# A change to a kernel

A Trainium2 kernel in raw Bass for eight cores. Each change is traced through the code before it is run; then its result is given, and at the end why.

## The inputs

From the reference program:

~~~python
kernel_name = 'mk_recurrent_d1_jaxref_1024_1282f0'
~~~

The reference program's inputs, by name, type and shape, before any split over the cores:

~~~text
L0_attn_hidden: float32 [16, 2048, 1024]
L0_attn_norm1_w: float32 [1024]
L0_attn_norm2_w: float32 [1024]
L0_attn_g_wq: float32 [1024, 1024]
L0_attn_g_kv_down: float32 [1024, 256]
L0_attn_g_k_up: float32 [256, 256]
L0_attn_g_v_up: float32 [256, 256]
L0_attn_g_wo: float32 [1024, 1024]
L0_attn_l_wq: float32 [1024, 1024]
L0_attn_l_wk: float32 [1024, 256]
L0_attn_l_wv: float32 [1024, 256]
L0_attn_l_wo: float32 [1024, 1024]
L0_ffn_W_fc: float32 [4096, 1024]
L0_ffn_b_fc: float32 [4096]
L0_ffn_A_fc: float32 [16, 1024]
L0_ffn_B_fc: float32 [4096, 16]
L0_ffn_W_proj: float32 [1024, 4096]
L0_ffn_b_proj: float32 [1024]
L0_ffn_A_proj: float32 [16, 4096]
L0_ffn_B_proj: float32 [1024, 16]
~~~

## The kernel

This version passes the check below. Parts that the changes do not touch are left out, as marked.

~~~python
import math
import numpy as np
import concourse.bass as bass
import concourse.mybir as mybir
from concourse.bass_utils import run_bass_kernel_spmd
F32 = mybir.dt.float32
F16 = mybir.dt.float16
BF16 = mybir.dt.bfloat16
I32 = mybir.dt.int32
AF = mybir.ActivationFunctionType
ALU = mybir.AluOpType
AXX = mybir.AxisListType.X
D = 1024
LAT = 256
T = 2048
NSEQ = 2
F = 4096
PI = math.pi
TWO_PI = 2.0 * math.pi
EPS_LN = 1e-5
EPS_RMS = 1e-6
BASES = (1000000.0, 10000.0)
MAGIC = 12582912.0
ACT_COMBO_SET = 6
ACT_TRIG_SET = 9
ACT_GELU_SET = 10
ACT_SILU_SET = 18
CALLS = [(0, 0), (1, 0), (0, 1), (1, 1)]
UNITS = [(s, a, sp) for s, a in CALLS for sp in range(4)]
# ... lines 30 to 46 left out
CORES = list(range(-1, 17))
EMPTY = {-1: 64, 16: 24}
STEPS = {c: 8 * len(steps(*UNITS[c][1:])) if 0 <= c < 16 else 0 for c in CORES}
PACE = {c: 3 if STEPS[c] == 24 else 1 for c in CORES}
TICKS = {c: STEPS[c] * PACE[c] or EMPTY[c] for c in CORES}
T0, N0 = {}, {}
_t = _n = 0
for _c in CORES:
    T0[_c], N0[_c] = _t, _n
    _t += TICKS[_c]
    _n += STEPS[_c]
T_END, N_STEPS = _t + 12, _n
STEP, TICK = [], []
for _c in range(16):
    _bl = steps(*UNITS[_c][1:])
    for _p in range(8):
        for _i, (_parts, _tri) in enumerate(_bl):
            TICK.append(T0[_c] + PACE[_c] * (len(STEP) - N0[_c]))
            STEP.append((_c, _p, _parts, _tri, _i == 0, _i == len(_bl) - 1))
STEP_AT = {_t: _n for _n, _t in enumerate(TICK)}
MASKS = [0]
for _s in STEP:
    MASKS.append(MASKS[-1] + (1 if _s[3] else 0))
PAIR_END = [_n for _n, _s in enumerate(STEP) if _s[5]]
def width(n):
    parts = STEP[n][2]
    return min(p[1] for p in parts), max(p[2] for p in parts)
LAG, HOLD = {1: 3, 3: 6}, {1: 4, 3: 7}
V_TICK, VALUES = [], {}
for _n, _s in enumerate(STEP):
    _t = TICK[_n] + LAG[PACE[_s[0]]]
    if _n > 0:
        _t = max(_t, V_TICK[-1] + (HOLD[PACE[_s[0]]] if _s[4] else 0))
    while len(VALUES.get(_t, [])) >= 2:
        _t += 1
    V_TICK.append(_t)
    VALUES.setdefault(_t, []).append(_n)
N_PT = 8
N_Q = 64
QUANT = {7: 10, 8: 5, 9: 6, 10: 7, 11: 6, 12: 7, 13: 6, 14: 6, 15: 11}
CHUNKS = {-1: [(0, _c) for _c in range(8)], 0: [(0, _c) for _c in range(8, 12)],
          1: [(0, _c) for _c in range(12, 16)], 2: [(1, _c) for _c in range(8)],
          3: [(1, _c) for _c in range(8, 16)]}
def piece_cost(kind, u):
    if kind in ("lat", "q", "o"):
        return [512] * 8
    if kind == "kv":
        return [256] * (4 if UNITS[u][1] == 0 else 16)
    if kind == "kt":
        return [128] * 2
    if kind in ("sc1", "sc2"):
        return [128]
    return [128] * 8
def project_pieces(u):
    lat = [("lat", u, lc) for lc in range(2)] if UNITS[u][1] == 0 else []
    tiles = [[("q", u, t, 0), ("q", u, t, 1), ("kv", u, t)] for t in range(4)]
    turns = [[("qt", u, t), ("kt", u, t)] for t in range(4)]
    return lat, tiles, turns
def pieces(c):
    o = [[("o", c - 1, t, 0), ("o", c - 1, t, 1)] for t in range(4)] if c >= 1 else [[], [], [], []]
    z = [[("st", c - 1, t)] for t in range(4)] if c >= 1 and UNITS[c - 1][1] == 0 else [[], [], [], []]
    turn = [[("xt", s, k)] for s, k in CHUNKS.get(c, [])]
    if c + 1 > 15:
        seq = o[0] + o[1] + o[2] + o[3]
    else:
        lat, p, x = project_pieces(c + 1)
        if c == -1:
            return (turn[0] + turn[1] + turn[2] + turn[3] + lat + p[0] + turn[4] + p[1] + x[0] + turn[5] + p[2]
                    + x[1] + turn[6] + p[3] + x[2] + turn[7] + x[3])
        if c == 7:
            seq = (o[0] + o[1] + z[0] + o[2] + z[1] + o[3] + z[2] + lat + p[0] + z[3] + p[1] + x[0] + p[2] + x[1]
                   + p[3] + x[2] + x[3])
        elif c == 8:
            seq = (p[0] + o[0] + o[1] + z[0] + o[2] + z[1] + o[3] + z[2] + p[1] + x[0] + z[3] + p[2] + x[1] + p[3]
                   + x[2] + x[3])
        else:
            seq = (lat + p[0] + o[0] + p[1] + x[0] + z[0] + o[1] + p[2] + x[1] + z[1] + o[2] + p[3] + x[2] + z[2]
                   + o[3] + x[3] + z[3])
    extra, lead, tail = turn, 0, len(seq) // 4 if turn else 0
    if c == 7:
        seq = [("sc1", 0), ("sc1", 1)] + seq[:4] + [("sc2", 0), ("sc2", 1)] + seq[4:]
        extra, lead = [[("lt", j)] for j in range(5)], len(seq) // 3
    if c in QUANT:
        q0 = sum(QUANT[k] for k in QUANT if k < c)
        extra = extra + [[("cor", q0 + i, 0), ("cor", q0 + i, 1)] for i in range(QUANT[c])]
    out, done = [], 0
    for i, pc in enumerate(seq):
        out.append(pc)
        while done < len(extra) and (done + 1) * (len(seq) - lead - tail) <= (i + 1 - lead) * len(extra):
            out += extra[done]
            done += 1
    return out
FOUR = (-1, 0, 4) + tuple(range(8, 17))
SLOT, FIRST, DONE = {}, {}, {}
FILL, LATEST = {}, {}
AFTER_STEPS, AFTER_PIECES = {}, {}
EMIT = {}
X_TICK = {}
for _c in CORES:
    FILL[_c] = pieces(_c)
    _costs = [(pc, piece_cost(pc[0], pc[1])) for pc in FILL[_c]]
    _total = sum(sum(k) for _, k in _costs)
    _room = TICKS[_c] - (5 if TICKS[_c] > 32 else 8)
    _spent, _tick = 0, T0[_c]
    for pc, ks in _costs:
        _bank = min((6, 7, 2, 3) if _c in FOUR else (6, 7), key=lambda b: LATEST[b][1] if b in LATEST else -1)
        _before = LATEST[_bank][0] if _bank in LATEST else None
        SLOT[pc] = (_bank, SLOT[_before][1] + 1 if _before else 0)
        LATEST[_bank] = (pc, len(SLOT))
        if _bank < 4 and _c > 0 and _c - 1 not in FOUR and (_c, _bank) not in AFTER_STEPS.values():
            AFTER_STEPS[pc] = (_c, _bank)
        early = T0[_c]
        if pc[0] in ("qt", "kt"):
            early = DONE[("kv",) + pc[1:]] + 7
        elif pc[0] == "o":
            early = V_TICK[N0[_c] - 1 if _c < 16 else N_STEPS - 1] + 4
        elif pc[0] == "st":
            early = DONE[("o",) + pc[1:] + (1,)] + 3
        elif pc[0] == "xt" and _c == -1:
            early = 7 + 3 * pc[2] + (8 if pc[2] > 3 else 0)
        elif pc[0] == "sc2":
            early = DONE[("sc1", pc[1])] + 3
        elif pc[0] == "lt":
            early = T0[7] + 34
        elif pc[0] == "cor" and pc[2] == 0 and pc[1] > 0:
            early = DONE[("cor", pc[1] - 1, 1)] + 4
        elif pc == ("cor", 0, 0):
            early = T0[7] + 82
        if pc[0] in ("lat", "q") and pc[1] not in X_TICK:
            _u, (_s, _a, _sp) = pc[1], UNITS[pc[1]]
            if _a == 0:
                X_TICK[_u] = max(DONE[("xt", _s, 4 * _sp + 3)] + 3, DONE[("kv", _u - 2, 3)] + 1 if _u > 1 else 0)
            else:
                X_TICK[_u] = T0[_u - 2] + 4
            early = max(early, X_TICK[_u] + 3)
        if _before:
            early = max(early, DONE[_before] + 1)
        for k in ks:
            while _tick < early or (_c >= 0 and _spent > (_tick - T0[_c] + 1) * _total / _room):
                _tick += 1
            FIRST.setdefault(pc, _tick)
            EMIT.setdefault(_tick, []).append(pc)
            _spent += k
        DONE[pc] = _tick
    if _c in FOUR and _c + 1 not in FOUR and _c < 16:
        AFTER_PIECES[N0[_c + 1] + 1 - N0[_c + 1] % 2] = [LATEST[b][0] for b in (2, 3)]
def fbank(pc):
    return SLOT[pc][0]
def fsem(pc):
    return (6, 7, 2, 3).index(SLOT[pc][0])
def fcount(pc):
    return SLOT[pc][1]
def score_pair(n):
    return n % 2 if STEP[n][0] not in FOUR else 0
AGENDA = {e: {} for e in ("DVE", "ACT", "POOL", "SP")}
def at(engine, tick, *item):
    AGENDA[engine].setdefault(tick, []).append(item)
for _P, _e in enumerate(PAIR_END):
    _t = V_TICK[_e]
    at("ACT", _t, "ln", _P)
    at("ACT", _t, "ex", _P)
    at("DVE", _t + 2, "mul", _P)
for _n, _s in enumerate(STEP):
    if _s[3]:
        at("POOL", TICK[_n] + 1, "mask", _n)
_last = -3
for _k in [k for c in sorted(CHUNKS) for k in CHUNKS[c]]:
    _t = max(_last + 3, FIRST[("xt",) + _k] - 7)
    _last = _t
    at("SP", _t if _k[1] > 3 or _k[0] else 0, "x_load", *_k)
    at("DVE", _t + 2, "ln_a", *_k)
    at("ACT", _t + 3, "ln_r", *_k)
    at("DVE", _t + 5, "ln_b", *_k)
    at("ACT", _t + 6, "ln_q", *_k)
    at("SP", _t + 6, "xn_store", *_k)
    assert FIRST[("xt",) + _k] >= _t + 5
W1_TICK = DONE[("xt", 0, 3)] + 1
for _k in range(11):
    at("ACT" if _k < 8 else "DVE", W1_TICK, "w1", _k)
at("DVE", W1_TICK, "table", 0)
for _k in range(2):
    at("ACT", DONE[("q", 0, 0, 1)] + 1, "sines", _k)
at("POOL", T0[0], "wo1")
N_W2 = 16
for _i in range(N_W2):
    _t = T0[3] + 7 * _i
    at("SP", _t, "w2_load", _i)
    at("DVE", _t + 3, "w2", _i)
    at("SP", _t + 4, "w2_store", _i)
_m0, _m1 = T0[4] + 8, T0[7] - 8
for _i in range(64):
    _t = _m0 + (_m1 - _m0) * _i // 64
    at("SP", _t, "mx_load", _i)
    at("DVE", _t + 1, "mx", _i)
N_LORA = 7
for _i in range(N_LORA):
    _t = T0[7] + 8 + 10 * _i
    at("SP", _t, "l_load", _i)
    at("DVE", _t + 5, "l_cast", _i)
at("SP", T0[7], "wq2")
for _i in range(4):
    at("SP", T0[15] + 2 + 8 * _i, "f_load", _i)
at("POOL", DONE[("o", 7, 3, 1)] + 1, "wo2")
for _i in range(N_Q):
    _t = FIRST[("cor", _i, 0)]
    at("SP", max(_t - 11, DONE[("lt", 4)] + 2), "q_load", _i)
    at("ACT", _t - 6, "q_round", _i)
    at("POOL", _t - 5, "q_int", _i, 0)
    at("POOL", _t - 4, "q_int", _i, 1)
    at("SP", DONE[("cor", _i, 1)] + 2, "q_store", _i)
for _u in range(1, 16):
    at("SP", X_TICK[_u], "x_turn", _u)
def by_scalar(pc):
    kind, u = pc[:2]
    if kind == "xt":
        return u == 0 and 4 <= pc[2] < 12
    return kind in ("lat", "cor") or (kind == "q" and u < 2) or (kind in ("kv", "qt", "kt") and u == 0)
for pc in SLOT:
    _d = DONE[pc]
    if by_scalar(pc):
        at("ACT", _d + 1, *pc)
    if pc[0] in ("lat", "cor"):
        pass
    elif pc[0] in ("q", "qt", "kt", "lt", "sc1", "sc2"):
        if not by_scalar(pc):
            at("DVE", _d + 1, *pc)
    elif pc[0] in ("xt", "st"):
        if not by_scalar(pc):
            at("DVE", _d + 1, *pc)
        at("SP", _d + 2, "turn_store", *pc)
    elif pc[0] == "kv":
        if not by_scalar(pc):
            at("DVE", _d + 1, *pc)
        at("DVE", _d + 1, "norm_a", *pc[1:])
        at("ACT", _d + 2, "norm_r", *pc[1:])
        at("DVE", _d + 3, "norm_b", *pc[1:])
        at("DVE", _d + 4, "turn", *pc[1:])
        at("DVE", _d + 5, "rope", *pc[1:])
    elif pc[0] == "o":
        at("DVE", _d + 1, *pc)
        if pc[3] == 0:
            at("SP", max(FIRST[pc] - 6, T0[pc[1]] + 5), "ld", pc[1], pc[2])
        else:
            if UNITS[pc[1]][1] == 0:
                at("ACT", _d + 2, "r2", pc[1], pc[2])
            at("SP", _d + 2, "st", pc[1], pc[2])
URGENT = {"mul": 1, "ln": 1, "ex": 1, "mask": 1, "ln_a": 2}
def agenda(engine, tick):
    return sorted(AGENDA[engine].get(tick, []), key=lambda it: URGENT.get(it[0], 0 if it in SLOT else 3))
class Count:
    def __init__(self, sem):
        self.sem, self.n = sem, 0
    def up(self, ins):
        ins.then_inc(self.sem, 1)
        self.n += 1
def build_program():
    nc = bass.Bass("TRN2", target_bir_lowering=False)
    def inp(name, shape):
        return nc.dram_tensor(name, shape, F32, kind="ExternalInput").ap()
    x = inp("x", [NSEQ, T, D])
    n1w, n2w = inp("norm1_w", [D]), inp("norm2_w", [D])
    g_wq, g_kvd = inp("g_wq", [D, D]), inp("g_kv_down", [D, LAT])
    g_kup, g_vup, g_wo = inp("g_k_up", [LAT, LAT]), inp("g_v_up", [LAT, LAT]), inp("g_wo", [D, D])
    l_wq, l_wk = inp("l_wq", [D, D]), inp("l_wk", [D, LAT])
    l_wv, l_wo = inp("l_wv", [D, LAT]), inp("l_wo", [D, D])
    W_fc, b_fc = inp("W_fc", [F, D]), inp("b_fc", [F])
    A_fc, B_fc = inp("A_fc", [16, D]), inp("B_fc", [F, 16])
    W_pj, b_pj = inp("W_proj", [D, F]), inp("b_proj", [D])
    A_pj, B_pj = inp("A_proj", [16, F]), inp("B_proj", [D, 16])
    out = nc.dram_tensor("out", [NSEQ, T, D], F32, kind="ExternalOutput").ap()
    def scratch(name, shape):
        return nc.dram_tensor(name, shape, BF16, kind="Internal").ap()
    xnd = scratch("xnd", [NSEQ * T, D])
    s1d = scratch("s1d", [NSEQ * T, D])
    sdd = scratch("sdd", [NSEQ * T, D])
    xnT, s1T = scratch("xnT", [32, 128, 1024]), scratch("s1T", [32, 128, 1024])
    wqT = scratch("wqT", [64, 128, 1024])
    w2d = scratch("w2d", [D, 1536])
    NCOL = 106368
    arena = nc.alloc_sbuf_tensor("arena", [128, NCOL], BF16)
    top = [0]
    def take(ncols, dtype=BF16, rows=(0, 128), dims=None):
        off = top[0]
        top[0] = off + ncols
        assert top[0] <= NCOL, top[0]
        ap = arena[rows[0]:rows[1], off:off + ncols]
        if dtype != BF16:
            ap = ap.bitcast(dtype)
        if dims is not None:
            kw = {f"f{i}": d for i, d in enumerate(dims)}
            ap = ap.rearrange(f"p ({' '.join(kw)}) -> p {' '.join(kw)}", **kw)
        return ap
    id_bf, id_f16, id_f32, ones_bf = take(128), take(128, F16), take(256, F32), take(64)
    ones_f32 = take(256, F32, rows=(0, 1))
    epsc, lncol, scl = take(16, F32), take(64, F32), take(16, F32)
    lnst = [take(16, F32) for _ in range(2)]
    P0 = top[0]
    w_off = top[0]
    wkv = take(4096)
    kvd = wkv[:, 0:2048].rearrange("p (k n) -> p k n", k=8)
    kup = wkv[:, 2048:2560].rearrange("p (k n) -> p k n", k=2)
    vup = wkv[:, 2560:3072].rearrange("p (k n) -> p k n", k=2)
    wk2 = wkv[:, 0:2048].rearrange("p (k n) -> p k n", k=8)
# ... lines 350 to 366 left out
    ptb = [take(1024, dims=(2, 512)) for _ in range(N_PT)]
    rec = take(1024, F32)
    qk = [take(1280, F16) for _ in range(2)]
    qkn, qks = take(1280, F16), take(1280, F16)
# ... lines 371 to 422 left out
    ps = nc.alloc_psum_tensor("ps", [128, 4096], F32)
    ps16 = ps[:].bitcast(F16)
    psbf = ps[:].bitcast(BF16)
    def bank(i):
        return ps[:, 512 * i:512 * (i + 1)]
    def sem(name):
        return nc.alloc_semaphore(name=name)
    def sems(name, n):
        return [nc.alloc_semaphore(name=f"{name}{i}") for i in range(n)]
    ones_set, pool_const, dve_const, n12_in = sem("ones_set"), sem("pool_const"), sem("dve_const"), sem("n12_in")
    freq_set, freq_ps, inv_set, tred_set, sin_set = (
        sem("freq_set"), sem("freq_ps"), sem("inv_set"), sems("tred_set", 2), sem("sin_set"))
    dve_seq, act_seq, pool_seq = sem("dve_seq"), sem("act_seq"), sem("pool_seq")
    w1_in, w1_set, kvw_set, wo1_in, wo2_in = sems("w1_in", 3), sem("w1_set"), sem("kvw_set"), sem("wo1_in"), sem("wo2_in")
    w2_in, w2_set, w2_st, wq2_in = sem("w2_in"), sem("w2_set"), sem("w2_st"), sem("wq2_in")
# ... lines 438 to 447 left out
    cos_set = sem("cos_set")
    qk_ps, exp_set, msk_set, pv_ps = sem("qk_ps"), sem("exp_set"), sem("msk_set"), sem("pv_ps")
    rec_set, mul_set = sem("rec_set"), sem("mul_set")
    ld_in, s_st, r2_ss, r2_set = sems("ld_in", 2), sems("s_st", 2), sem("r2_ss"), sem("r2_set")
    fx_in, wfc_in, wpj_in, b_in = sems("fx_in", 2), sems("wfc_in", 4), sems("wpj_in", 2), sem("b_in")
# ... lines 453 to 455 left out
    N_POOL, N_DVE = 5, 5
    N_PAIR = len(PAIR_END)
    def load_table(s, set_id):
        s.add_instruction(mybir.InstLoadActFuncSet(
            name=nc.get_next_instruction_name(), act_func_set_id=set_id, ins=[], outs=[]))
    def tile(u, t):
        s, a, sp = UNITS[u]
        return 4 * u + t, s, 4 * sp + t, 16 * s + 4 * sp + t
    turns = [pc for pc in SLOT if pc[0] in ("xt", "st")]
    def turn_no(pc):
        return turns.index(pc)
    def chunk(m):
        if m in (2, 3):
            return x_more[m - 2], m, 1
        return xb[m % 2], m % 2, (1 if m < 2 else m // 2)
    def normed(m):
        return xt_more[m - 2] if m in (2, 3) else xt[m % 2]
    def turned_in(pc):
        return xnf[0][:, pc[2]] if pc[0] == "xt" and pc[1] == 0 and pc[2] < 4 else tT[turn_no(pc) % 2]
# ... lines 475 to 488 left out
    def w_rows(w, k):
        return w[128 * k:128 * (k + 1), :]
    def quant_tile(w, i):
        if i < 32:
            return w[0][128 * i:128 * (i + 1), :]
        j = i - 32
        return w[1][128 * (j // 4):128 * (j // 4 + 1), 1024 * (j % 4):1024 * (j % 4 + 1)]
    def pe_program(t):
        def free(pc):
            if fcount(pc) > 0:
                t.wait_ge(fl_ev[fsem(pc)], fcount(pc))
            if pc in AFTER_STEPS:
                t.wait_ge(exp_set, N0[AFTER_STEPS[pc][0]])
        def full(pc, i):
            i.then_inc(fl_ps[fsem(pc)], 1)
        def input_in(u):
            if u == 0:
                for k in range(4):
                    pc = ("xt", 0, k)
                    t.wait_ge(fl_ev[fsem(pc)], fcount(pc) + 1)
            else:
                t.wait_ge(xnf_in[u % 2], 16 * ((u + 1) // 2))
        def lat(pc):
            _, u, lc = pc
            if lc == 0:
# ... lines 514 to 517 left out
            for k in range(8):
                i = t.matmul(bank(fbank(pc)), kvd[:, k, 128 * lc:128 * (lc + 1)], xnf[u % 2][:, :, k, :],
                             start=(k == 0), stop=(k == 7))
                if k == 7:
                    full(pc, i)
                yield
        def query(pc):
# ... lines 525 to 532 left out
            for k in range(8):
                i = t.matmul(bank(fbank(pc)), xnf[u % 2][:, tci, k, :],
                             wq[:, k, 512 * half:512 * (half + 1)], start=(k == 0), stop=(k == 7))
                if k == 7:
                    full(pc, i)
                yield
        def keyval(pc):
            _, u, tci = pc
            cols = slice(128 * tci, 128 * (tci + 1))
            free(pc)
            b = bank(fbank(pc))
            if UNITS[u][1] == 0:
                for lc in range(2):
                    t.wait_ge(fl_ev[fsem(("lat", u, lc))], fcount(("lat", u, lc)) + 1)
                for j, w in enumerate((kup, vup)):
                    for lc in range(2):
# ... lines 549 to 575 left out
        def project_out(pc):
            _, u, tci, half = pc
            if tci == 0 and half == 0:
                t.wait_ge(mul_set, 8 * (u + 1))
                if u == 0:
                    t.wait_ge(wo1_in, 16 * 4)
# ... lines 582 to 584 left out
            for k in range(8):
                i = t.matmul(bank(fbank(pc)), attn_m[u % 2][:, k, 128 * tci:128 * (tci + 1)],
                             wo[:, k, 512 * half:512 * (half + 1)], start=(k == 0), stop=(k == 7))
                if k == 7:
                    full(pc, i)
                yield
        def lora_turn(pc):
            j = pc[1]
            c0 = 1024 * fbank(pc)
            t.wait_ge(l_set, 1 if j < 4 else 2)
            free(pc)
            for k in range(8):
                i = t.transpose(psbf[0:16, c0 + 128 * k:c0 + 128 * (k + 1)],
                                lstg[:, 16 * (8 * j + k):16 * (8 * j + k + 1)], id_bf)
                if k == 7:
                    full(pc, i)
                yield
        def scale(pc):
            kind, wi = pc
            b = bank(fbank(pc))
            if kind == "sc1":
                t.wait_ge(mx_set, 32 * (wi + 1))
# ... lines 607 to 614 left out
        def correct(pc):
# ... lines 616 to 623 left out
            free(pc)
            b = bank(fbank(pc))
            for j in range(4):
                k = 4 * half + j
# ... lines 628 to 643 left out
        def turn_rows(pc):
# ... lines 645 to 654 left out
            for k in range(8):
# ... lines 656 to 658 left out
                yield
        kinds = {"lat": lat, "q": query, "kv": keyval, "qt": turned, "kt": turned, "o": project_out,
                 "lt": lora_turn, "sc1": scale, "sc2": scale, "cor": correct,
                 "xt": turn_rows, "st": turn_rows}
        def spare(c):
            for pc in FILL[c]:
                for _ in kinds[pc[0]](pc):
                    yield
        def scores(n):
            u, p, parts, tri, first, last = STEP[n]
            if n == N0[u]:
                last = {}
                for pc in [(kind, u, tci) for tci in range(4) for kind in ("kv", "qt", "kt")]:
                    last[fsem(pc)] = max(last.get(fsem(pc), 0), fcount(pc) + 1)
                for b in last:
# ... lines 674 to 679 left out
            for kc, s0, s1, q0 in parts:
                for h in range(2):
                    i = t.matmul(bank(2 * score_pair(n) + h)[:, s0:s1],
                                 k1f[u // 4 % 2][64 * h:64 * h + 64, p // 4, 128 * kc:128 * (kc + 1)],
                                 q1f[u % 2][64 * h:64 * h + 64, p, q0:q0 + s1 - s0], start=True, stop=True)
            i.then_inc(qk_ps, 1)
        def values(n):
# ... lines 687 to 691 left out
            if first and 8 * u + p > 0:
                t.wait_ge(mul_set, 8 * u + p)
            for j, (kc, s0, s1, q0) in enumerate(parts):
                for h in range(2):
                    t.matmul(bank(4)[64 * h:64 * h + 64, q0:q0 + s1 - s0],
                             vb[u // 4 % 2][:, kc, p // 4, 64 * h:64 * h + 64], ptb[n % N_PT][:, h, s0:s1],
                             start=(first and j == 0), stop=(last and j == len(parts) - 1))
# ... lines 699 to 702 left out
            for j, (s0, s1, q0) in enumerate(sums):
                for h in range(2):
                    i = t.matmul(bank(5)[64 * h:64 * h + 64, q0:q0 + s1 - s0], ones_bf, ptb[n % N_PT][:, h, s0:s1],
                                 start=(first and j == 0), stop=(last and j == len(sums) - 1))
            i.then_inc(pv_ps, 1)
        t.wait_ge(freq_set, 2)
        t.wait_ge(dve_const, N_DVE)
        t.matmul(bank(0)[:, 0:64], ones_f32, frow[0:1, 32:96], start=True, stop=True).then_inc(freq_ps, 1)
        t.wait_ge(pool_const, N_POOL)
        for c in CORES:
            work = spare(c)
            for tick in range(T0[c], T0[c] + TICKS[c]):
                for m in VALUES.get(tick, []):
                    values(m)
                if tick in STEP_AT:
                    scores(STEP_AT[tick])
                for _ in EMIT.get(tick, []):
                    next(work)
            for _ in work:
                raise AssertionError("work left over")
        for sp in range(8):
            t.wait_ge(fx_in[sp % 2], 16 * (sp // 2 + 1))
            for fk in range(32):
                n = 32 * sp + fk
                if sp == 0 and fk % 8 == 0:
                    t.wait_ge(wfc_in[fk // 8], 16)
                if sp == 0 and fk == 0:
                    t.wait_ge(mul_set, N_PAIR)
                    for b in LATEST:
                        t.wait_ge(fl_ev[fsem(LATEST[b][0])], fcount(LATEST[b][0]) + 1)
                if n >= 4:
                    t.wait_ge(gl_set, n - 3)
                for k in range(8):
                    i = t.matmul(bank(fk % 4), wfcT[:, fk, k, :], fx[sp % 2][:, :, k, :],
                                 start=(k == 0), stop=(k == 7))
                i.then_inc(fc_ps, 1)
            for tci in range(4):
                for half in range(2):
                    n = 8 * sp + 2 * tci + half
                    if n >= 4:
                        t.wait_ge(pj_ev, n - 3)
                    for fk in range(32):
                        if sp == 0 and tci == 0 and fk == 0:
                            t.wait_ge(wpj_in[half], 16)
                        if tci == 0 and half == 0 and (fk == 0 or fk >= 28):
                            t.wait_ge(gl_set, 32 * sp + max(fk + 1, 28))
                        i = t.matmul(bank(4 + n % 4), h2[:, fk, 128 * tci:128 * (tci + 1)],
                                     wpjT[:, 4 * half:4 * half + 4, fk // 8, fk % 8, :], start=(fk == 0), stop=(fk == 31))
                    i.then_inc(pj_ps, 1)
    def act_program(s_):
        seq = Count(act_seq)
        def rsqrt(src, tmp, dst, n, eps, done):
            seq.up(s_.activation(tmp, src, AF.Ln, scale=1.0 / n, bias=eps))
            s_.wait_ge(act_seq, seq.n)
            s_.activation(dst, tmp, AF.Exp, scale=-0.5).then_inc(done, 1)
        def exponent(n):
            q0, q1 = width(n)
            j = score_pair(n)
            s_.wait_ge(qk_ps, n + 1)
            if n >= N_PT:
                s_.wait_ge(pv_ps, n - N_PT + 1)
            s_.activation(ptb[n % N_PT][:, :, q0:q1],
                          ps[:, 1024 * j:1024 * (j + 1)].rearrange("p (h q) -> p h q", h=2)[:, :, q0:q1],
                          AF.Exp, scale=0.125).then_inc(exp_set, 1)
        def item(kind, *arg):
            if kind == "ln":
                P = arg[0]
                s_.wait_ge(pv_ps, PAIR_END[P] + 1)
                if P > 0:
                    s_.wait_ge(mul_set, P)
                seq.up(s_.activation(rec, bank(5), AF.Ln))
            elif kind == "ex":
                s_.wait_ge(act_seq, seq.n)
                s_.activation(rec, rec, AF.Exp, scale=-1.0).then_inc(rec_set, 1)
            elif kind == "lat":
                u, lc = arg
                pc = ("lat", u, lc)
                b = fsem(pc)
                s_.wait_ge(fl_ps[b], fcount(pc) + 1)
                if lc == 0 and u > 0:
                    last = ("kv", u - 1, 3)
                    s_.wait_ge(fl_ps[fsem(last)], fcount(last) + 1)
                s_.activation(latf[:, lc, :], bank(fbank(pc)), AF.Copy).then_inc(fl_ev[b], 1)
            elif kind in ("q", "kv"):
                n, s, c, m = tile(arg[0], arg[1])
                pc = (kind,) + arg
                b = fsem(pc)
                src = bank(fbank(pc))
                rcol = r1b[:, m:m + 1]
                s_.wait_ge(fl_ps[b], fcount(pc) + 1)
                s_.wait_ge(r1_set, m + 1)
                if kind == "q":
                    if n >= 2:
                        s_.wait_ge(nrm_set, n - 1)
                    s_.activation(qk[n % 2][:, 512 * arg[2]:512 * (arg[2] + 1)], src, AF.Copy,
                                  scale=rcol).then_inc(fl_ev[b], 1)
                else:
                    if arg[1] == 0:
                        for j in range(2):
                            s_.wait_ge(xn_st[j], 32)
                    s_.activation(qk[n % 2][:, 1024:1280], src[:, 0:256], AF.Copy, scale=rcol)
                    s_.activation(vb[0][:, c], src[:, 256:512].rearrange("p (a x) -> p a x", a=2), AF.Copy,
                                  scale=rcol).then_inc(fl_ev[b], 1)
            elif kind == "xt":
                pc = (kind,) + arg
                b = fsem(pc)
                c0 = 1024 * fbank(pc)
                j = turn_no(pc)
                s_.wait_ge(fl_ps[b], fcount(pc) + 1)
                if j >= 6:
                    s_.wait_ge(tT_st[j % 2], 16 * (j // 2))
                s_.activation(turned_in(pc), psbf[:, c0:c0 + 1024].rearrange("p (k q) -> p k q", k=8),
                              AF.Copy).then_inc(fl_ev[b], 1)
            elif kind in ("qt", "kt"):
                u, t_ = arg
                pc = (kind, u, t_)
                b = fsem(pc)
                c0 = 1024 * fbank(pc)
                s_.wait_ge(fl_ps[b], fcount(pc) + 1)
                if kind == "qt":
                    s_.activation(q1f[0][:, :, 128 * t_:128 * (t_ + 1)],
                                  ps16[:, c0:c0 + 1024].rearrange("p (a q) -> p a q", a=8), AF.Copy).then_inc(fl_ev[b], 1)
                else:
                    s_.activation(k1f[0][:, :, 128 * t_:128 * (t_ + 1)],
                                  ps16[:, c0:c0 + 256].rearrange("p (a q) -> p a q", a=2), AF.Copy).then_inc(fl_ev[b], 1)
            elif kind == "norm_r":
                n = 4 * arg[0] + arg[1]
                s_.wait_ge(ss_set, n + 1)
                if n >= 2:
                    s_.wait_ge(nrm_set, n - 1)
                rsqrt(lnc[n % 2][:, 0:20], lnc[n % 2][:, 0:20], lnr[n % 2], 64, epsc[:, 1:2], rs_set)
# ... lines 834 to 847 left out
            elif kind == "w1":
# ... lines 849 to 855 left out
                for a in range(2):
                    for b in range(2):
                        i = s_.activation(dst6[:, a, :, b], src6[:, a, b].transpose([0, 1, 3, 2]), AF.Copy,
                                          scale=n12[:, k:k + 1])
                i.then_inc(w1_set, 1)
            elif kind == "sines":
                b, = arg
                if b == 0:
                    load_table(s_, ACT_TRIG_SET)
                s_.wait_ge(tred_set[b], 1)
                sines, cosines = [red.rearrange("p (a i) -> p a i", a=16) for red in tabs[b][3]]
                s_.activation(tab[b][1][:, :, 0, :], sines, AF.Sin, scale=-1.0)
                s_.activation(tab[b][1][:, :, 1, :], sines, AF.Sin).then_inc(sin_set, 1)
                s_.wait_ge(tred_set[b], 2)
                s_.activation(tab[b][0], cosines, AF.Sin).then_inc(sin_set, 1)
                if b == 1:
                    load_table(s_, ACT_COMBO_SET)
            elif kind == "q_round":
# ... lines 874 to 876 left out
                if i == 0:
                    s_.wait_ge(scl_set, 2)
                s_.activation(qwi[i % 2], qwi[i % 2], AF.Identity, scale=scl[:, 2 * wi + 1:2 * wi + 2],
                              bias=epsc[:, 2:3]).then_inc(qy_set, 1)
            elif kind == "cor":
# ... lines 882 to 886 left out
                if half == 0 and i >= 2:
                    s_.wait_ge(qw_st[i % 2], 16 * (i // 2))
                s_.activation(qw_o[i % 2][:, 512 * half:512 * (half + 1)], bank(fbank(pc)), AF.Copy,
                              scale=scl[:, 2 * wi:2 * wi + 1]).then_inc(fl_ev[b], 1)
            else:
                raise AssertionError(kind)
# ... lines 893 to 895 left out
        for b in range(2):
            s_.activation(frow[0:1, 32 * (b + 1):32 * (b + 2)], frow[0:1, 0:32], AF.Exp,
                          scale=-math.log(BASES[b]) / 32.0).then_inc(freq_set, 1)
        s_.wait_ge(x_in[1], 16)
        for j in range(2):
# ... lines 901 to 917 left out
        last = ("o", 15, 3, 1)
        s_.wait_ge(mul_set, N_PAIR)
        s_.wait_ge(fl_ps[fsem(last)], fcount(last) + 1)
        for sp in range(8):
            load_table(s_, ACT_GELU_SET)
            for fk in range(32):
                n = 32 * sp + fk
                s_.wait_ge(fc_ps, n + 1)
                if fk == 0 and sp > 0:
                    s_.wait_ge(pj_ps, 8 * sp)
                s_.activation(h2[:, fk, :], bank(fk % 4), AF.Gelu, bias=bfc[:, fk:fk + 1]).then_inc(gl_set, 1)
            load_table(s_, ACT_SILU_SET)
            for tci in range(4):
# ... lines 931 to 933 left out
    def dve_program(v):
        seq = Count(dve_seq)
        def follow(ins):
            seq.up(ins)
            v.wait_ge(dve_seq, seq.n)
        def rope_angles():
            v.wait_ge(inv_set, 1)
            v.wait_ge(pool_const, N_POOL)
            angles(v, 0, follow)
        squares = []
        def squares_free(sem_, value):
            if squares:
                v.wait_ge(*squares.pop())
            squares.append((sem_, value))
        def permuted(dst, src, col):
            src6 = src.rearrange("p (a b c d e) -> p a b c d e", a=2, b=2, c=4, d=32, e=2)
            dst6 = dst.rearrange("p (a c b e d) -> p a c b e d", a=2, c=4, b=2, e=2, d=32)
            for a in range(2):
                for b in range(2):
                    i = v.tensor_scalar(dst6[:, a, :, b], src6[:, a, b].transpose([0, 1, 3, 2]), col, None, ALU.mult)
            return i
        def halves(ap):
            return ap.rearrange("p (h i two) -> p h two i", two=2, i=32)
        def heads(ap):
            return ap.rearrange("p (h two i) -> p h two i", two=2, i=32)
# ... lines 959 to 963 left out
                    i = v.tensor_scalar(kvd[:, j, :], st_d[:, j, :], n12[:, j:j + 1], None, ALU.mult)
                i.then_inc(kvw_set, 1)
            elif k == 9:
                for j in range(2):
                    i = v.tensor_copy(kup[:, j, :].rearrange("p (h two i) -> p h two i", two=2, i=32),
                                      halves(st_k[:, j, :]))
                i.then_inc(kvw_set, 1)
            else:
                v.tensor_copy(vup, st_v).then_inc(kvw_set, 1)
        def w2(i):
            k = i % 8
            v.wait_ge(w2_in, 16 * (i + 1) if i < 8 else 16 * (8 + 2 * (i - 7)))
            if i > 0:
                v.wait_ge(w2_st, 16 * i)
            col = n12[:, 8 + k:9 + k]
            if i < 8:
                permuted(wst, wtmp, col).then_inc(w2_set, 1)
            else:
                v.tensor_scalar(wst[:, 0:256].rearrange("p (h two i) -> p h two i", two=2, i=32),
                                halves(wtmp[:, 0:256]), col, None, ALU.mult)
                v.tensor_scalar(wst[:, 256:512], wtmp[:, 256:512], col, None, ALU.mult).then_inc(w2_set, 1)
        def maximum(i):
            b, wi = i % 2, i // 32
            v.wait_ge(mx_in[b], 16 * (i // 2 + 1))
            v.tensor_reduce(lncol[:, 20 + b:21 + b], mxb[b], AXX, ALU.max,
                            apply_absolute_value=True).then_inc(mx_free, 1)
            v.wait_ge(mx_free, i + 1)
            mx = lncol[:, 16 + wi:17 + wi]
            if i % 32 == 0:
                v.tensor_copy(mx, lncol[:, 20 + b:21 + b]).then_inc(mx_set, 1)
            else:
                v.wait_ge(mx_set, i)
                v.tensor_tensor(mx, mx, lncol[:, 20 + b:21 + b], ALU.max).then_inc(mx_set, 1)
        def l_cast(i):
            v.wait_ge(l_in, 16 * (i + 1))
            if i == 0:
                v.wait_ge(w2_st, 16 * N_W2)
                v.tensor_copy(lstg[:, 0:512], ltmp[:, 0:512]).then_inc(l_set, 1)
            elif i == 1:
                v.tensor_copy(lstg[:, 512:640], ltmp[:, 0:128]).then_inc(l_set, 1)
            elif i == 2:
                v.wait_ge(scl_set, 2)
                v.tensor_scalar(a_fc, ltmp[0:16, :], scl[0:16, 1:2], 2.0, ALU.mult, ALU.mult).then_inc(l_set, 1)
            else:
                v.tensor_scalar(a_pj[:, 1024 * (i - 3):1024 * (i - 2)], ltmp[32:48, :], scl[32:48, 3:4], 2.0,
                                ALU.mult, ALU.mult).then_inc(l_set, 1)
        def item(kind, *arg):
            pc = (kind,) + arg
            if pc in SLOT:
                b = fsem(pc)
                v.wait_ge(fl_ps[b], fcount(pc) + 1)
                src = bank(fbank(pc))
                c0 = 1024 * fbank(pc)
            if kind == "mul":
                P = arg[0]
                u, pr = P // 8, P % 8
                v.wait_ge(rec_set, P + 1)
                if u >= 2 and pr == 0:
                    old = ("o", u - 2, 3, 1)
                    v.wait_ge(fl_ps[fsem(old)], fcount(old) + 1)
                v.tensor_tensor(attn_m[u % 2][:, pr, :], bank(4), rec, ALU.mult).then_inc(mul_set, 1)
            elif kind in ("q", "kv"):
                n, s, c, m = tile(arg[0], arg[1])
                a = UNITS[arg[0]][1]
                rcol = (r1b if a == 0 else r2b)[:, m:m + 1]
                if kind == "kv" and arg[0] == 1:
                    v.wait_ge(r1_set, m + 1)
                if kind == "q":
                    if arg[2] == 0:
                        v.wait_ge(r1_set if a == 0 else r2_set, m + 1)
                    v.tensor_scalar(qk[n % 2][:, 512 * arg[2]:512 * (arg[2] + 1)], src, rcol, None,
                                    ALU.mult).then_inc(fl_ev[b], 1)
                else:
                    u = arg[0]
                    v.tensor_scalar(qk[n % 2][:, 1024:1280], src[:, 0:256], rcol, None, ALU.mult)
                    if u >= 8 and u % 4 == 0 and arg[1] == 0:
                        v.wait_ge(pv_ps, N0[u - 4])
                    v.tensor_scalar(vb[u // 4 % 2][:, c], src[:, 256:512].rearrange("p (a x) -> p a x", a=2), rcol,
                                    None, ALU.mult).then_inc(fl_ev[b], 1)
            elif kind == "norm_a":
                n = 4 * arg[0] + arg[1]
                kv = ("kv",) + arg
                v.wait_ge(fl_ev[fsem(kv)], fcount(kv) + 1)
                for half in range(2):
                    q = ("q",) + arg + (half,)
                    if by_scalar(q):
                        v.wait_ge(fl_ev[fsem(q)], fcount(q) + 1)
                squares_free(ss_set, n + 1)
                follow(v.tensor_tensor(sqj[:, 0:1280], qk[n % 2], qk[n % 2], ALU.mult))
                v.tensor_reduce(lnc[n % 2][:, 0:20], sqj[:, 0:1280].rearrange("p (h i) -> p h i", i=64), AXX,
                                ALU.add).then_inc(ss_set, 1)
            elif kind == "norm_b":
                n, s, c, m = tile(*arg)
                a = UNITS[arg[0]][1]
                v.wait_ge(rs_set, n + 1)
                if n > 0:
                    v.wait_ge(trn_set, n)
                    v.wait_ge(cos_set, n)
                v.tensor_tensor(qkn.rearrange("p (h i) -> p h i", i=64), qk[n % 2].rearrange("p (h i) -> p h i", i=64),
                                lnr[n % 2].unsqueeze(2).broadcast_to([128, 20, 64]), ALU.mult).then_inc(nrm_set, 1)
            elif kind == "turn":
                n, s, c, m = tile(*arg)
                a = UNITS[arg[0]][1]
                v.wait_ge(nrm_set, n + 1)
                if n > 0:
                    v.wait_ge(rope_set, n)
                else:
                    v.wait_ge(sin_set, 4)
                src2 = qkn.rearrange("p (h two i) -> p h two i", two=2, i=32)
                dst2 = qks.rearrange("p (h two i) -> p h two i", two=2, i=32)
                for x_ in range(2):
                    sinb = tab[a][1][:, c, x_, :].unsqueeze(1).broadcast_to([128, 20, 32])
                    i = v.tensor_tensor(dst2[:, :, x_, :], src2[:, :, 1 - x_, :], sinb, ALU.mult)
# ... lines 1077 to 1101 left out
            elif kind == "o":
# ... lines 1103 to 1114 left out
                if half == 1 and UNITS[u][1] == 0:
# ... lines 1116 to 1119 left out
                    v.scalar_tensor_tensor(sqj[:, 0:1024], s1b[n % 2], 1.0, s1b[n % 2], ALU.bypass, ALU.mult,
                                           accum_out=lncol[:, 6 + m % 2:7 + m % 2]).then_inc(r2_ss, 1)
            elif kind == "ln_a":
                m = 16 * arg[0] + arg[1]
                st = lnst[m % 2]
# ... lines 1125 to 1185 left out
        v.wait_ge(freq_ps, 1)
        v.tensor_copy(invb, bank(0)[:, 0:64]).then_inc(inv_set, 1)
        for tick in range(T_END):
            for it in agenda("DVE", tick):
                item(*it)
        v.wait_ge(b_in, 32)
# ... lines 1192 to 1194 left out
        for n in range(32):
# ... lines 1196 to 1198 left out
            for half in range(2):
                m = 2 * n + half
                cols = slice(512 * half, 512 * (half + 1))
                v.wait_ge(pj_ps, m + 1)
                v.scalar_tensor_tensor(gbuf[b][:, cols], bank(4 + m % 4), 1.0, bpj[:, cols], ALU.bypass,
                                       ALU.add).then_inc(pj_ev, 1)
            v.wait_ge(si_set, n + 1)
# ... lines 1206 to 1210 left out
    def pool_program(p):
        def wo_load(w, done):
            for gp in range(2):
                for h in range(2):
                    r0 = 512 * gp + 256 * h
                    p.dma_start(out=wo[64 * h:64 * h + 64, 4 * gp:4 * gp + 4, :],
                                in_=w[r0:r0 + 256, :].rearrange("(k r) n -> r k n", k=4)).then_inc(done, 16)
        def item(kind, *arg):
            if kind == "mask":
                n = arg[0]
                tri = STEP[n][3]
                p.wait_ge(exp_set, n + 1)
                for j, (which, col) in enumerate(tri):
                    ap = ptb[n % N_PT][:, :, col:col + 128]
                    if which == "c":
                        i = p.affine_select(out=ap, in_=ap, pattern=[[0, 2], [1, 128]], compare_op=ALU.is_ge, fill=0.0,
                                            base=0, channel_multiplier=-1)
                    else:
                        i = p.affine_select(out=ap, in_=ap, pattern=[[0, 2], [-1, 128]], compare_op=ALU.is_ge,
                                            fill=0.0, base=-1, channel_multiplier=1)
                i.then_inc(msk_set, 1)
            elif kind == "q_int":
                i, half = arg
                p.wait_ge(qy_set, i + 1)
                if i > 1:
                    old = ("cor", i - 2, half)
                    p.wait_ge(fl_ps[fsem(old)], fcount(old) + 1)
                cols = slice(512 * half, 512 * (half + 1))
                p.tensor_scalar(qw_i[i % 2][:, cols], qwi[i % 2][:, cols], MAGIC, None, ALU.subtract).then_inc(qi_set, 1)
            elif kind == "wo1":
                p.wait_ge(sin_set, 4)
                p.wait_ge(xn_set, 4)
                wo_load(g_wo, wo1_in)
            elif kind == "wo2":
                old = ("o", 7, 3, 1)
                p.wait_ge(fl_ps[fsem(old)], fcount(old) + 1)
                wo_load(l_wo, wo2_in)
            else:
                raise AssertionError(kind)
# ... lines 1250 to 1260 left out
        p.wait_ge(inv_set, 1)
        seq = Count(pool_seq)
        def follow(ins):
            seq.up(ins)
            p.wait_ge(pool_seq, seq.n)
        angles(p, 1, follow)
        for tick in range(T_END):
            for it in agenda("POOL", tick):
                item(*it)
        for n in range(34):
            if n < 32:
                b = n % 2
                s, c = n // 16, n % 16
                if n == 0:
                    for st in range(2):
                        p.wait_ge(s_st[st], 16 * 32)
                        p.wait_ge(qw_st[st], 16 * 32)
                    p.wait_ge(mul_set, N_PAIR)
                if n >= 2:
                    p.wait_ge(y_set, n - 1)
# ... lines 1281 to 1288 left out
    def sp_program(q):
        def fx_load(sp):
            if sp >= 2:
                q.wait_ge(fc_ps, 32 * (sp - 1))
            q.dma_start(out=fx[sp % 2].rearrange("p t k q -> p t (k q)"),
                        in_=xnT[4 * sp:4 * sp + 4].rearrange("t p n -> p t n")).then_inc(fx_in[sp % 2], 16)
        def wfc_load(j):
            q.dma_start(out=wfcT[:, 8 * j:8 * j + 8].rearrange("p t k q -> p t (k q)"),
                        in_=wqT[8 * j:8 * j + 8].rearrange("t p n -> p t n")).then_inc(wfc_in[j], 16)
        def item(kind, *arg):
# ... lines 1299 to 1323 left out
            elif kind == "x_turn":
# ... lines 1325 to 1333 left out
                if u >= 2:
                    last = ("kv", u - 2, 3)
                    q.wait_ge(fl_ps[fsem(last)], fcount(last) + 1)
                q.dma_start(out=xnf[u % 2].rearrange("p t k q -> p t (k q)"),
# ... lines 1338 to 1370 left out
            elif kind == "wq2":
                last = ("kv", 7, 3)
                q.wait_ge(fl_ps[fsem(last)], fcount(last) + 1)
                q.wait_ge(w2_st, 16 * N_W2)
# ... lines 1375 to 1417 left out
            elif kind == "f_load":
                j = arg[0]
                last = ("kv", 15, 3)
                q.wait_ge(fl_ps[fsem(last)], fcount(last) + 1)
                if j < 2:
# ... lines 1423 to 1425 left out
                elif j == 2:
                    q.wait_ge(pv_ps, N0[12])
                    fx_load(0)
                else:
# ... lines 1430 to 1437 left out
        for b in range(2):
            q.wait_ge(s_st[b], 16 * 32)
            q.wait_ge(qw_st[b], 16 * 32)
        q.wait_ge(mul_set, N_PAIR)
        last = ("o", 15, 3, 1)
        q.wait_ge(fl_ps[fsem(last)], fcount(last) + 1)
# ... lines 1444 to 1457 left out
_INPUT_MAP = [
# ... lines 1459 to 1483 left out
~~~

## The check

Each version is built for the chip and then run in the instruction-level simulator with its race detector on. The run must end, and the outputs must be finite and agree with the reference within bounds. A version can fail by a data race, a semaphore race, a deadlock, NaN or inf, wrong values, a read of memory that it has not written, or a refusal by the build. The simulator fills memory that was never written with NaN and refuses most reads of bytes that still belong to an earlier tile. The race detector takes semaphore waits and drains, with what follows from them, as order. Queue order serves between TensorE's matmuls and transposes, except in the row-tile case below; on another engine it does not order a compute instruction's write after an earlier compute instruction's read, whatever the distance. It also counts as data races, when nothing orders them, two engines on one PSUM bank and 32-partition quadrant, reads included; two matmuls from different row tiles of one tiling mode into one bank and quadrant; and two Pool instructions in which different Q7 cores both read or both write the same 16 partitions, the cores being counted from each operand's start partition. A wait on an engine's compute instruction covers its earlier compute instructions. Most reads of SBUF or PSUM bytes last written under another tensor's name are refused, padding included.

## Change 1, to the kernel above

~~~diff
--- before.py
+++ after.py
@@ -111,8 +111,8 @@
     else:
         lat, p, x = project_pieces(c + 1)
         if c == -1:
-            return (turn[0] + turn[1] + turn[2] + turn[3] + lat + p[0] + turn[4] + p[1] + x[0] + turn[5] + p[2]
-                    + x[1] + turn[6] + p[3] + x[2] + turn[7] + x[3])
+            return (turn[0] + turn[1] + turn[2] + turn[3] + lat + p[0] + p[1] + turn[4] + x[0] + p[2] + turn[5] + x[1]
+                    + p[3] + turn[6] + x[2] + turn[7] + x[3])
         if c == 7:
             seq = (o[0] + o[1] + z[0] + o[2] + z[1] + o[3] + z[2] + lat + p[0] + z[3] + p[1] + x[0] + p[2] + x[1]
                    + p[3] + x[2] + x[3])
@@ -203,9 +203,7 @@
     AGENDA[engine].setdefault(tick, []).append(item)
 for _P, _e in enumerate(PAIR_END):
     _t = V_TICK[_e]
-    at("ACT", _t, "ln", _P)
-    at("ACT", _t, "ex", _P)
-    at("DVE", _t + 2, "mul", _P)
+    at("DVE", _t + 1, "mul", _P)
 for _n, _s in enumerate(STEP):
     if _s[3]:
         at("POOL", TICK[_n] + 1, "mask", _n)
@@ -225,7 +223,7 @@
     at("ACT" if _k < 8 else "DVE", W1_TICK, "w1", _k)
 at("DVE", W1_TICK, "table", 0)
 for _k in range(2):
-    at("ACT", DONE[("q", 0, 0, 1)] + 1, "sines", _k)
+    at("ACT", DONE[("kv", 0, 0)] + 3, "sines", _k)
 at("POOL", T0[0], "wo1")
 N_W2 = 16
 for _i in range(N_W2):
@@ -290,7 +288,7 @@
             if UNITS[pc[1]][1] == 0:
                 at("ACT", _d + 2, "r2", pc[1], pc[2])
             at("SP", _d + 2, "st", pc[1], pc[2])
-URGENT = {"mul": 1, "ln": 1, "ex": 1, "mask": 1, "ln_a": 2}
+URGENT = {"mul": 1, "mask": 1, "ln_a": 2}
 def agenda(engine, tick):
     return sorted(AGENDA[engine].get(tick, []), key=lambda it: URGENT.get(it[0], 0 if it in SLOT else 3))
 class Count:
@@ -765,16 +763,7 @@
                           ps[:, 1024 * j:1024 * (j + 1)].rearrange("p (h q) -> p h q", h=2)[:, :, q0:q1],
                           AF.Exp, scale=0.125).then_inc(exp_set, 1)
         def item(kind, *arg):
-            if kind == "ln":
-                P = arg[0]
-                s_.wait_ge(pv_ps, PAIR_END[P] + 1)
-                if P > 0:
-                    s_.wait_ge(mul_set, P)
-                seq.up(s_.activation(rec, bank(5), AF.Ln))
-            elif kind == "ex":
-                s_.wait_ge(act_seq, seq.n)
-                s_.activation(rec, rec, AF.Exp, scale=-1.0).then_inc(rec_set, 1)
-            elif kind == "lat":
+            if kind == "lat":
                 u, lc = arg
                 pc = ("lat", u, lc)
                 b = fsem(pc)
@@ -1017,6 +1006,10 @@
             if kind == "mul":
                 P = arg[0]
                 u, pr = P // 8, P % 8
+                v.wait_ge(pv_ps, PAIR_END[P] + 1)
+                if P > 0:
+                    v.wait_ge(mul_set, P)
+                v.reciprocal(rec, bank(5)).then_inc(rec_set, 1)
                 v.wait_ge(rec_set, P + 1)
                 if u >= 2 and pr == 0:
                     old = ("o", u - 2, 3, 1)
~~~

### Trace

1. Hunks in diff order.
   - `pieces(-1)`: `p[1]` moves ahead of `turn[4]`, and the later groups shift. This touches fill banks 6, 7, 2, 3 and the ticks derived from `DONE`/`FIRST` of the pieces from there on in core -1.
   - Agenda: the ACT items `ln` and `ex` go, and `mul` moves from `_t + 2` to `_t + 1`.
   - `sines` moves from `DONE[("q", 0, 0, 1)] + 1` to `DONE[("kv", 0, 0)] + 3`.
   - `URGENT` loses `ln` and `ex`.
   - The ACT `item` loses the Ln/Exp pair on `rec`, with its waits on `pv_ps`, `mul_set` and `act_seq`.
   - The DVE `mul` gains waits on `pv_ps` and `mul_set`, and `v.reciprocal(rec, bank(5))`, which increments `rec_set`.

2. Ticks of core -1, new order. `T0[-1]` is 0. The pacing test carries `_c >= 0`, so here only `early` advances `_tick`. Core -1 is in `FOUR`, so banks rotate 6, 7, 2, 3.
   - `xt` 0 to 3 have early 7, 10, 13, 16, on banks 6, 7, 2, 3.
   - `X_TICK[0]` is 16 + 3 = 19, so `lat 0` is at 22 (bank 6) and `lat 1` at 22 (bank 7).
   - `q(0,0,0)` is at 22 (bank 2) and `q(0,0,1)` at 22 (bank 3).
   - `kv(0,0)` on bank 6 follows `lat 0`, so it is at 23.
   - `q(0,1,0)` (bank 7), `q(0,1,1)` (bank 2) and `kv(0,1)` (bank 3) each follow a piece done at 22, so all are at 23.
   - `xt 4` is at 27, and `qt`/`kt` of tile 0 at 23 + 7 = 30.
   - `q(0,2,*)` is at 30, `kv(0,2)` at 31, `xt 5` at 31, and `qt`/`kt` of tile 1 at 31.
   - `q(0,3,*)` and `kv(0,3)` are at 32, `xt 6` at 33, `x[2]` and `xt 7` at 38, `x[3]` at 39.
   Everything ends before tick 64, so `work left over` does not fire.

3. Does the assertion on `xt` loads hold? The values of `_t` are 0, 3, 6, 9, 20, 24, 27, 31. `FIRST` for `xt 6` is 33 against 27 + 5 = 32, and for `xt 7` it is 38 against 36. The assertion holds for the moved pieces.

4. The same ticks in the old order, for comparison. `kv(0,0)` was at 23, then `turn[4]` pushed the tick to 27, and `kv(0,1)` landed at 27. The gap between the two `kv` pieces was 4 ticks; now it is 0.

5. What hangs on that gap? For each `kv`, the agenda puts on DVE `norm_a` at `_d + 1`, `norm_b` at `_d + 3`, `turn` at `_d + 4` and `rope` at `_d + 5`. With both at `_d` = 23:
   - tick 24: `norm_a(0,0)`, `norm_a(0,1)`
   - tick 26: `norm_b(0,0)`, `norm_b(0,1)`
   - tick 27: `turn(0,0)`, `turn(0,1)`
   - tick 28: `rope(0,0)`, `rope(0,1)`
   The loop `for tick in range(T_END)` with `for it in agenda("DVE", tick)` issues all of tick 26 before tick 27. These items all have sort key 3, and the sort only acts within a tick.

6. The waits of `norm_b` for n = 1: `v.wait_ge(rs_set, n + 1)`, then under `if n > 0:` `v.wait_ge(trn_set, n)` and `v.wait_ge(cos_set, n)`. So it needs `trn_set` >= 1 and `cos_set` >= 1 before it overwrites the single `qkn` buffer. Tile 0's reader of `qkn` is `turn(0,0)`, whose `dst2 = qks` products read `src2 = qkn`. That item is queued on DVE at tick 27, behind the wait.

7. Could `trn_set` reach 1 some other way? The increment itself lies in the lines left out after the `turn` loop (1077 to 1101). `turn` is agenda work of DVE only, and `ACT`, `POOL` and `SP` get no `turn` or `rope` item. No printed line increments `trn_set` elsewhere. The wait guards `qkn` against reuse while `turn` of tile n - 1 still reads it, so the increment has to come from that read or later. Either way `turn(0,0)` cannot issue before `norm_b(0,1)`. `turn(0,0)` needs only `nrm_set` >= 1 and `sin_set` >= 4, both of which would be met, but its place in the queue is behind. DVE is strict FIFO by the Trainium skill's page on the TensorE clock gate, which describes ACT and DVE queues so. The instruction stream blocks at the wait for ever.

8. In the old order `norm_b(0,1)` sat at 27 + 3 = 30, after `turn(0,0)` at 27 and `rope(0,0)` at 28, so both counts were already queued ahead. That resolves why the earlier version runs. A second instance exists now: `kv(0,2)` at 31 and `kv(0,3)` at 32 put `norm_b(0,3)` at 35, ahead of `rope(0,2)` at 36. It would matter if `cos_set` comes from `rope`, whose lines are left out.

9. Does the moved `sines` change this? It is on ACT at 26, after `kv(0,0)` and `kv(0,1)` evacuate at 24 and `norm_r` runs at 25. Items 0 and 1 are adjacent in the agenda, so the trig and combo table loads bracket only the sine work. `norm_r` uses Ln and Exp before the trig load. The table buffers in `tabs` live longer, and their layout is left out, so an overlap with `sqj` or `vb` cannot be judged here. Nothing in it frees the DVE wait.

10. The reciprocal: is it legal and ordered? It has one PSUM input, `bank(5)`, and writes fp32 `rec` of 512 columns in SBUF; VectorE reads PSUM and the engine has a reciprocal. `pv_ps` >= `PAIR_END[P] + 1` orders it after the PE sums. `mul_set` >= P orders it after the previous read of `rec`, and `rec_set` >= P + 1 orders the multiply after it. PE's next pair waits `mul_set` >= 8u + p, which covers the reads of banks 4 and 5.

11. Does `mul` at V + 1 create another cycle? Values run at tick V ahead of that tick's fill, and earlier PE pieces need DVE evacuations at ticks <= V - 1, which precede `mul`. ACT items ahead of the last `exp` of a pair sit at ticks <= V, as the old `ln` at tick V required, and their DVE producers are earlier. No cycle is visible here.

12. Weighing: the reciprocal closes by its three waits, and the `sines` layout stays open. The blocked `norm_b(0,1)` arises on every schedule, because it is a self-wait within one in-order queue, and it comes in core -1, before any score step. ACT `q(0,2,0)` passes with `nrm_set` >= 1, but `turn(0,1)` never issues and `sin_set` cannot help. The forecast is a run that stops with DVE waiting on `trn_set`.

Verdict before the run: it deadlocks (chance of passing: 4 in 100).

### Result

The version deadlocked.

~~~text
DeadlockException: Deadlock detected!
simulate(): machine quiescent with 5 timeline(s) still parked — deadlock:
  Core 0: DVE waits for an instruction of its own.
  Core 0: DVE is stuck at I-22427 (EventSemaphore, just before kernel.py:1055): trn_set (Sem165) is 0 and must be >= 1. DVE I-22433 (TensorTensor, kernel.py:1069) would add 1, but comes 6 instructions after this wait, on the same engine; 63 more instructions would add to it.
  Core 0: PL is stuck at I-26858 (EventSemaphore, just before kernel.py:1219): exp_set (Sem169) is 0 and must be >= 1. ACT I-18230 (Activation, kernel.py:762) would add 1, but comes 79 instructions after I-18151, where ACT is stuck; 767 more instructions would add to it.
  Core 0: SP is stuck at I-28565 (EventSemaphore, just before kernel.py:1307): xn_set (Sem147) is 5 and must be >= 6. DVE I-22457 (TensorScalarPtr, kernel.py:1135) would add 1, but comes 30 instructions after I-22427, where DVE is stuck; 26 more instructions would add to it.
  Core 0: ACT is stuck at I-18151 (EventSemaphore, just before kernel.py:753): rms_ss (Sem148) is 5 and must be >= 6. DVE I-22458 (TensorScalarPtr, kernel.py:1136) would add 1, but comes 31 instructions after I-22427, where DVE is stuck; 26 more instructions would add to it.
  Core 0: PE is stuck at I-174 (EventSemaphore, just before kernel.py:569): rope_set (Sem166) is 0 and must be >= 1. DVE I-22442 (TensorTensor, kernel.py:1081) would add 1, but comes 15 instructions after I-22427, where DVE is stuck; 63 more instructions would add to it.
~~~

## Trying a fix

Steps 5 to 7 found this. The wait for trn_set at 1 before line 1055 is norm_b(0,1); the increment at line 1069, 6 instructions later, is turn(0,0). A repair must space the kv pieces; pacing kv alone keeps the new piece order and also covers step 8's pair.

~~~diff
--- before.py
+++ after.py
@@ -163,4 +163,6 @@
         elif pc[0] == "st":
             early = DONE[("o",) + pc[1:] + (1,)] + 3
+        elif pc[0] == "kv" and _c == -1 and pc[2] > 0:
+            early = DONE[("kv", pc[1], pc[2] - 1)] + 4
         elif pc[0] == "xt" and _c == -1:
             early = 7 + 3 * pc[2] + (8 if pc[2] > 3 else 0)
~~~

The kv pieces land at 23, 27, 31 and 35, so each norm_b comes two ticks after the previous tile's rope: 30 after 28, 34 after 32, 38 after 36. The last turned piece is at 42, below 64, and the load assertion holds with 35 against 33 and 38 against 36. What remains is a fault the deadlock hid: later sines over shared buffers, or an order that the dropped ACT waits supplied. That risk is moderate. Chance of passing: 77 in 100.

The patched version passed the check.

The run confirms that spacing the `kv` pieces clears the deadlock; it was in the simulator, not on a chip. The patch cures the queue order. Spacing the `kv` pieces is one repair, not the only one as "must" says. By the ticks a gap of 2 would do, so 4 is wider than needed. The piece order stays, but `kv(0,1)` no longer shares tick 23 with `kv(0,0)`, and the last turned piece moves from 39 to 42. The condition `_c == -1` leaves other cores' gaps unenforced. The forecast's shared buffers under `sines` were a guess at left-out lines.

## Why change 1 failed

A wait must stand behind its producer when both are in one engine's queue. Here the queue is laid out by tick, and within a tick, for equal sort keys, by order of entry. Since `norm_b` falls at `_d + 3` and the previous tile's `turn` at `_d + 4`, the reported wait on `trn_set` needs at least 1 tick between consecutive `kv` pieces. If `cos_set` comes from `rope` at `_d + 5`, whose lines are left out, they need at least 2. Before the change, `turn[4]` supplied 4.

The rule comes from the code's queue order and the message. A chip would hang too: the wait precedes its own producer in one instruction stream, and the Trainium skill's TensorE clock-gate page calls the DVE queue strict FIFO.

The trace in hindsight. The forecast of a deadlock was right, and steps 5 to 7 decided it. The recounted ticks of steps 2 to 4 hold. Step 12 is false where it says "ACT `q(0,2,0)` passes": ACT is parked at `rms_ss` >= 6, which by the ticks is likely `ln_q` of the sixth chunk, at 24 + 6 = 30, and that piece comes to ACT only at 31. The missing count fits `ln_b` of that chunk at 29, behind the blocked `norm_b(0,1)`; its `ln_a` sorts ahead in tick 26.

Step 7 inferred the `trn_set` increment from left-out lines; the message confirms it. Step 8's second instance rested on left-out lines and no message tests it; the patched version moves `kv(0,3)` to 35, so `norm_b(0,3)` falls at 38, after `rope(0,2)` at 36. Step 9's `tabs` layout was left out; the patched version passes with `sines` still at 26, and likewise with the reciprocal of steps 10 and 11.

To carry over. When a change reorders work that sets the ticks of an engine's static agenda, recompute the ticks of consecutive tiles and check that each wait on a count that the same engine raises still comes after its producer in that engine's queue.
